# A change to a kernel

A Trainium2 kernel in raw Bass. Each change is traced through the code before it is run; then its result is given, and at the end why.

## The inputs

From the reference program:

~~~python
kernel_name = 'mk_prb_d4_jaxref_r8_78a222'
~~~

The reference program's inputs, by name, type and shape:

~~~text
L0_attn_x: float32 [2, 1024, 128]
L0_attn_Wq: float32 [128, 128]
L0_attn_bq: float32 [128]
L0_attn_Wdown: float32 [128, 32]
L0_attn_bdown: float32 [32]
L0_attn_Wup: float32 [32, 256]
L0_attn_bup: float32 [256]
L0_attn_Wout: float32 [128, 128]
L0_attn_bout: float32 [128]
L0_ffn_Ws: float32 [128, 8]
L0_ffn_bs: float32 [8]
L0_ffn_Wg: float32 [8, 128, 344]
L0_ffn_Wu: float32 [8, 128, 344]
L0_ffn_Wd: float32 [8, 344, 128]
L1_attn_W_in: float32 [128, 512]
L1_attn_conv_k: float32 [4, 128, 256]
L1_attn_conv_b: float32 [256]
L1_attn_W_x: float32 [256, 96]
L1_attn_W_dt: float32 [64, 256]
L1_attn_b_dt: float32 [256]
L1_attn_A_log: float32 [256, 16]
L1_attn_D: float32 [256]
L1_attn_W_out: float32 [256, 128]
L1_ffn_Wg: float32 [128, 16]
L1_ffn_w1: float32 [16, 128, 512]
L1_ffn_w2: float32 [16, 512, 128]
L2_attn_W_qkv: float32 [128, 384]
L2_attn_b_qkv: float32 [384]
L2_attn_W_proj: float32 [128, 128]
L2_attn_b_proj: float32 [128]
L2_ffn_gate_w: float32 [32, 128]
L2_ffn_w1: float32 [32, 128, 96]
L2_ffn_w3: float32 [32, 128, 96]
L2_ffn_w2: float32 [32, 96, 128]
L2_ffn_e_bias: float32 [32]
L3_attn_w_q: float32 [128, 1024]
L3_attn_w_k: float32 [128, 1024]
L3_attn_w_v: float32 [128, 1024]
L3_attn_w_o: float32 [1024, 128]
L3_ffn_hasher_w: float32 [32, 128]
L3_ffn_keys: float32 [32, 32]
L3_ffn_values_down: float32 [32, 128, 32]
L3_ffn_values_up: float32 [32, 32, 128]
L3_ffn_scale: float32 [1]
~~~

## The kernel

This version passes the check below. Parts that the changes do not touch are left out, as marked.

~~~python
from contextlib import ExitStack
import numpy as np
import concourse.bass as bass
from concourse import mybir
F32 = mybir.dt.float32
BF16 = mybir.dt.bfloat16
U32 = mybir.dt.uint32
ALU = mybir.AluOpType
ACT = mybir.ActivationFunctionType
AX = mybir.AxisListType
P = 128
D = 128
B = 2
T = 1024
NT = B * T
TILES = NT // P
CH = 512
# ... lines 18 to 22 left out
    def __init__(self, sem, base=0):
        self.sem, self.base, self.n = sem, base, 0
# ... lines 25 to 30 left out
class Tensors:
    pass
# ... lines 33 to 39 left out
    s.sb = lambda name, shape, dt=F32: s.ctx.enter_context(nc.sbuf_tensor(name + tag, shape, dt))
    def sem(name):
        handle = s.ctx.enter_context(nc.semaphore(name + tag))
        if g is not None:
            g.used.append(handle)
        return handle
    s.sem = sem
    s.used = []
    return s
def clear_semaphores(nc, semaphores):
    numbers = sorted(sem.num for sem in semaphores)
    with nc.Block() as block:
        @block.gpsimd
        def _(pool):
            while numbers:
                first = last = numbers.pop(0)
                while numbers and numbers[0] <= last + 1:
                    last = numbers.pop(0)
# ... lines 58 to 61 left out
        loaded = s.sem("setup_loaded")
# ... lines 63 to 74 left out
def residual_norm(nc, g, first, last):
    s = open_scope(nc, g)
    ps = g.ps
    with s.ctx:
# ... lines 79 to 82 left out
        xn = g.xn
        turned = s.sem("ln_turned")
# ... lines 85 to 107 left out
        def _(dve):
# ... lines 109 to 127 left out
            done.inc(nc.vector.reciprocal(rstd[:], std[:]))
            done.wait(dve)
            for i in range(TILES):
                op = nc.vector.tensor_scalar(xn[:, i, :], g.x[:, i, :], mv[:, i, 0:1], rstd[:, i:i + 1],
                                             ALU.subtract, ALU.mult)
                if i % 4 == 3:
                    op.then_inc(normed, 1)
            for q in range(0, 4, 2):
                dve.wait_ge(xturned, q + 1)
                nc.vector.tensor_copy(g.xnT[:, q * CH:(q + 1) * CH], ps[:, 4 + q, :]).then_inc(xcopied, 1)
            dve.wait_ge(xcopied, 4)
        @block.scalar
        def _(act):
            if last:
# ... lines 142 to 144 left out
            for q in range(1, 4, 2):
                act.wait_ge(xturned, q + 1)
                nc.scalar.copy(g.xnT[:, q * CH:(q + 1) * CH], ps[:, 4 + q, :]).then_inc(xcopied, 1)
def finish(nc, g, out):
    s = open_scope(nc, g)
    with s.ctx:
        stored = s.sem("x_stored")
        block = s.ctx.enter_context(nc.Block())
        @block.sync
        def _(sp):
# ... lines 155 to 163 stand in the diff
    wup = s.sb("wup", [32, 3, P])
    wdown = s.sb("wdown", [P, 32])
    bdown = s.sb("bdown", [32, 1])
    bias = s.sb("bias", [P, 5, P])
    cos = s.sb("cos", [P, T // P, HD])
# ... lines 169 to 201 stand in the diff
    outd = s.sem("hm_out")
# ... lines 203 to 337 stand in the diff
PARTS = 2
KT = T // P
def stage_heads(sp, nc, qk, Q, K, n, landed):
    b, h0 = n // 4, (n % 4) * 4
    for dst, which, terms in ((Q, 0, SPLIT_Q), (K, 1, SPLIT_K)):
        src = qk[which].rearrange("s (h j) n -> s j h n", j=HD)
        for t, part in enumerate(terms):
            sp.dma_start(dst[HD * t:HD * (t + 1), :, :],
                         src[part][:, bass.ds(h0, 4), bass.ds(b * T, T)]).then_inc(landed, 16)
def project_qkv(nc, g, qk, Vp, Q, K, landed, W, qscale, send):
    s = open_scope(nc, g)
    ps = g.ps
    with s.ctx:
        wqk = s.sb("wqk", [P, 2, P])
        bias = s.sb("qk_bias", [P, 2])
# ... lines 353 to 357 left out
        loaded = s.sem("qk_loaded")
# ... lines 359 to 369 left out
        def _(sp):
# ... lines 371 to 374 left out
            with sp.Fori(0, NCH) as c:
                for j in range(2):
                    sp.wait_ge(lo_done, c * 2 + (j + 1))
                    dst = qk[j].rearrange("s p n -> p s n")[:, :, bass.ds(c * CH, CH)]
# ... lines 379 to 428 left out
def column_softmax_attention(nc, g, qk, Vp, Q, K, landed, W, outT, part, transfer, ahead):
    s = open_scope(nc, g)
    ps = g.ps
    AV = 6
    UN = KT * QUAD
    RING = 3
    PR = 8
    with s.ctx:
# ... lines 437 to 439 left out
        total = s.sb("total", [P, PR])
        inv = s.sb("inv", [P, 2, QUAD])
# ... lines 442 to 451 left out
        invd = s.sem("ca_inverse")
# ... lines 453 to 516 left out
            def weigh(n, jt):
                pe.wait_ge(vd, n * KT + (jt + 1 + VDL))
                if jt == 0:
                    pe.wait_ge(oc, n)
                for half in range(2):
                    a, b = max(jt * P, half * CH), (half + 1) * CH
                    if a >= b:
                        continue
                    for h in range(QUAD):
                        mm = nc.tensor.matmul(ps[32 * h:32 * h + 32, AV + half, a % CH:CH], vdiv[:, jt % 2, h, :],
                                              probs[:, (jt * QUAD + h) % PR, a:b],
                                              start=(jt == 0), stop=(jt == (3 if half == 0 else KT - 1)))
                mm.then_inc(av, 1)
# ... lines 530 to 546 left out
            def exp(n, u):
                jt = u // QUAD
                act.wait_ge(mx, n * UN + (u + 1))
                if u % QUAD == 0:
                    act.wait_ge(av, n * KT + (jt - 1 + AVL))
                bank = 2 * (u % RING)
                src = ps[:, bank:bank + 2, :].rearrange("p b n -> p (b n)")[:, jt * P:T]
                nc.scalar.activation(probs[:, u % PR, jt * P:T], src, ACT.Exp, bias=negmax[:, u % PR:u % PR + 1],
                                     accum_out=total[:, u % PR:u % PR + 1]).then_inc(ex, 1)
# ... lines 556 to 601 left out
def route(nc, g, W, combT, experts, top, kind, prefetch, meanwhile=None):
    s = open_scope(nc, g)
    ps = g.ps
    E = experts
# ... lines 606 to 611 left out
        scale = s.sb("scale", [P, 1])
# ... lines 613 to 620 left out
        total = s.sb("total", [P, TILES])
        inv = s.sb("inv", [P, TILES])
        rest = s.sb("rest", [P, TILES, E])
        parts = s.sb("parts", [P, TILES, 3, E], BF16)
        loaded = s.sem("rt_loaded")
# ... lines 626 to 632 left out
        turned = s.sem("rt_turned")
# ... lines 634 to 638 left out
        ALL = 16 * len(tiles)
# ... lines 640 to 743 left out
def gated_experts(nc, g, W, experts, hidden, top, kind, gated=True, add=False, add_xn=False, beside=None, meanwhile=None):
# ... lines 745 to 747 left out
    ps = g.ps
    GB, UB, CB, OB = 0, 2, 4, 5
# ... lines 750 to 757 left out
        loaded = [s.sem(f"ge_loaded{k}") for k in range(pieces)]
# ... lines 759 to 774 left out
        summed = s.sem("ge_out_summed")
        side = beside(nc, g, s, W) if beside else None
# ... lines 777 to 876 left out
    ps = g.ps
# ... lines 878 to 880 left out
        xs = s.sb("xs", [P, G, B * PADT])
# ... lines 882 to 884 left out
        loaded, ALL = t.loaded, 16 * len(t.weights)
# ... lines 886 to 895 left out
        zeroed, table_cleared, sent = s.sem("si_zeroed"), s.sem("si_table_cleared"), g.rows_sent
# ... lines 897 to 994 left out
    ps = g.ps
# ... lines 996 to 1007 left out
        loaded = s.sem("ss_loaded")
# ... lines 1009 to 1015 left out
        summed = s.sem("ss_summed")
        ycopied = s.sem("ss_y_copied")
        gatedd = s.sem("ss_gated")
        outd = s.sem("ss_out")
        outc = s.sem("ss_out_copied")
# ... lines 1021 to 1146 left out
        t.loaded = s.sem("si_loaded")
# ... lines 1148 to 1165 left out
    ps = g.ps
# ... lines 1167 to 1174 left out
        less = s.sb("less", [P, TILES, ES])
# ... lines 1176 to 1183 left out
        place = s.sb("place", [P, TILES, ES])
        loc = s.sb("loc", [P, TILES])
        valid = s.sb("valid", [P, TILES])
        total = s.sb("total", [P, TILES])
        row = s.sb("row", [P, 4, TILES])
        loaded = s.sem("sr_loaded")
        product = s.sem("sr_logits")
        expd = s.sem("sr_exp")
# ... lines 1192 to 1196 left out
        ALL = 16 * len(tiles)
# ... lines 1198 to 1261 left out
    ps = g.ps
    HB, OB, TB = 0, 2, 4
    with s.ctx:
        rows = s.sb("rows", [P, ES, D])
# ... lines 1266 to 1272 left out
        turned = s.sem("se_turned")
        tcopied = s.sem("se_turned_copied")
# ... lines 1275 to 1277 left out
        expd, lnd, clipd, dud = s.sem("se_exp"), s.sem("se_ln"), s.sem("se_clipped"), s.sem("se_du")
# ... lines 1279 to 1369 left out
    ps = g.ps
    PB, TB, OB = 2, 4, 6
# ... lines 1372 to 1387 left out
        total = s.sb("total3", [P, UN])
        inv = s.sb("inv3", [P, UN])
# ... lines 1390 to 1396 left out
        MOVES = 16 * STRIDE * STRIDE
# ... lines 1398 to 1401 left out
        invd = s.sem("da_inverse")
# ... lines 1403 to 1445 left out
            def project(n, b, j, bank):
                which, c = PROJ[j]
                if j == 0:
                    pe.wait_ge(wloaded, (n // B) * 16 + 16)
                if which in "qk":
                    a = b * T + c * CH
                    mm = nc.tensor.matmul(ps[:, bank, :], w[:, "qk".index(which), :], xr[:, a:a + CH], start=True, stop=True)
                else:
                    for k in range(4):
                        rows = xr[:, b * T + (4 * c + k) * P:b * T + (4 * c + k + 1) * P]
                        mm = nc.tensor.matmul(ps[:, bank, k * P:(k + 1) * P], rows, w[:, 2, :], start=True, stop=True)
                mm.then_inc(projected, 1)
# ... lines 1458 to 1475 left out
            def turn(n, b, qt, h):
                u = 2 * qt + h
                pe.wait_ge(divd, n * UN + (u + 1))
                at_least(pe, ev_dve, n * UN + u)
                at_least(pe, ev_act, n * UN + u)
                for k in range(width(qt) // P):
                    bank, at = (TB, 0) if k == 0 else (TB + 1, k - 1)
                    mm = nc.tensor.transpose(ps[:, bank, at * P:(at + 1) * P], probs[qt % 2][h][:, k * P:(k + 1) * P], g.ident[:])
                mm.then_inc(tr, 1)
# ... lines 1485 to 1543 left out
            def exp(n, b, qt, h):
                u = 2 * qt + h
                m = width(qt)
                act.wait_ge(mxd, n * UN + (u + 1))
                at_least(act, tr, n * UN + (u - 3))
                nc.scalar.activation(probs[qt % 2][h][:, 0:m], masked[h][:, 0:m], ACT.Exp, bias=negmax[:, u:u + 1],
                                     accum_out=total[:, u:u + 1]).then_inc(ex, 1)
            def copy_turned(n, b, qt, h):
                act.wait_ge(tr, n * UN + (2 * qt + h + 1))
                at_least(act, av, n * KT + (qt - 1))
                c0, c1 = halves(qt)[0], halves(qt)[-1] + 1
                src = ps[:, TB + 1, 0:(c1 - c0) * P].rearrange("p (c r m) -> p c r m", r=STRIDE, m=RES)
                nc.scalar.copy(farT[h][:, c0:c1, :, qt, :], src).then_inc(ev_act, 1)
            def copy_out(n, b, half):
                act.wait_ge(av, n * KT + 4 * (half + 1))
                dst = outT[:, bass.ds(n // B, 1), b * T + half * CH:b * T + (half + 1) * CH].rearrange("p a n -> p (a n)")
                nc.scalar.copy(dst, ps[:, OB + half, :]).then_inc(oc, 1)
# ... lines 1561 to 1620 left out
            def copy_turned(n, b, qt, h):
                dve.wait_ge(tr, n * UN + (2 * qt + h + 1))
                at_least(dve, av, n * KT + (qt - 1))
                nc.vector.tensor_copy(ownT[qt % 2][h][:], ps[:, TB, 0:P]).then_inc(ev_dve, 1)
# ... lines 1625 to 1661 left out
def route_to_slots(nc, g, A, W, r, experts, top, kind, blocks, dispatch, prefetch, clear):
    s = open_scope(nc, g)
    ps = g.ps
    E, K = experts, top
    FILL = 1024
    MOST = NT // P
# ... lines 1668 to 1686 left out
        total = s.sb("total", [P, TILES])
# ... lines 1688 to 1690 left out
        place = s.sb("place", [P, TILES, E])
        rows = s.sb("rows", [P, K, TILES])
        steps = s.sb("steps", [P, MOST])
# ... lines 1694 to 1696 left out
        base = s.sb("base", [P, E])
        one = s.sb("one", [P, E])
        number = s.sb("number", [P, 1])
        before = s.sb("before", [P, E])
        owner = s.sb("owner", [P, 1])
        loaded = s.sem("rs_loaded")
# ... lines 1703 to 1710 left out
        turned = s.sem("rs_owner_turned")
# ... lines 1712 to 1825 left out
def block_experts(nc, g, r, w, wd, hidden, experts, blocks, dispatch, results):
    s = open_scope(nc, g)
    ps = g.ps
    XT, GU, AT, YB = 0, 1, 3, 4
    QUADS, SLOTS = blocks // 4, 4
    with s.ctx:
# ... lines 1832 to 1835 left out
        aT = s.sb("aT", [hidden, 4 * P])
        yo = s.sb("yo", [P, 2, 4, D])
        xl = [s.sem(f"be_rows_loaded{e}") for e in range(SLOTS)]
        turned = s.sem("be_rows_turned")
        tcopied = s.sem("be_rows_turned_copied")
# ... lines 1841 to 1846 left out
        ycopied = s.sem("be_out_copied")
# ... lines 1848 to 1851 left out
        rows = lambda table, n: table[n * 4 * P:(n + 1) * 4 * P, :].rearrange("(k p) d -> p k d", p=P)
# ... lines 1853 to 1915 left out
        def _(act):
            def copy_out(n):
                act.wait_ge(down, n + 1)
                if n >= 2:
                    act.wait_ge(ystored[n % 2], 16 * (n // 2))
                nc.scalar.copy(yo[:, n % 2].rearrange("p k d -> p (k d)"), ps[:, YB, :]).then_inc(ycopied, 1)
            for n in range(QUADS):
# ... lines 1923 to 1926 left out
                if n:
                    copy_out(n - 1)
            copy_out(QUADS - 1)
        @block.vector
        def _(dve):
            def copy_rows(n):
                dve.wait_ge(turned, n + 1)
                if n:
                    dve.wait_ge(up, n)
                nc.vector.tensor_copy(xT[:], ps[:, XT, :]).then_inc(tcopied, 1)
            copy_rows(0)
            for n in range(QUADS):
# ... lines 1939 to 1941 left out
                nc.vector.tensor_tensor(four(a), four(act_g), gu[:, :, :, hidden:2 * hidden], ALU.mult).then_inc(ad, 1)
# ... lines 1943 to 1947 left out
                nc.vector.tensor_copy(aT[:], ps[0:hidden, AT, :]).then_inc(acopied, 1)
def mix_and_experts(nc, g, r, W, w, wd, wloaded, hidden, experts, blocks, dispatch, results, sent, got, back):
    s = open_scope(nc, g)
    ps = g.ps
    GB, UB, XT, AT, YB = 0, 1, 2, 3, 4
    FT = -(-hidden // P)
    WIDE = FT * P
    size = lambda j: min(P, hidden - j * P)
    QUADS, SLOTS = blocks // 4, 4
# ... lines 1957 to 1965 stand in the diff
        a = s.sb("a", [P, 2, WIDE])
        aT = s.sb("aT", [P, 2, WIDE])
        yo = s.sb("yo", [P, 2, 4, D])
        xl = [s.sem(f"me_rows_loaded{e}") for e in range(SLOTS)]
        acleared = s.sem("me_hidden_cleared")
        turned = s.sem("me_rows_turned")
        tcopied = s.sem("me_rows_turned_copied")
# ... lines 1973 to 1978 left out
        ycopied = s.sem("me_out_copied")
        ystored = [s.sem(f"me_out_stored{e}") for e in range(2)]
# ... lines 1981 to 1992 stand in the diff
            for q in range(SLOTS):
                sp.dma_start(xb[:, q], rows(dispatch, q)).then_inc(xl[q], 16)
            for q in range(QUADS):
                if q + SLOTS < QUADS:
                    sp.wait_ge(turned, q + 1)
                    sp.dma_start(xb[:, q % SLOTS], rows(dispatch, q + SLOTS)).then_inc(xl[q % SLOTS], 16)
                sp.wait_ge(ycopied, q + 1)
                sp.dma_start(rows(results, q), yo[:, q % 2]).then_inc(ystored[q % 2], 16)
# ... lines 2001 to 2003 left out
        def _(pool):
            nc.gpsimd.memset(a[:, :, hidden:WIDE], 0.0).then_inc(acleared, 1)
            def fetch(first, last):
                for e in range(2):
                    pool.wait_ge(ystored[e], 16 * QUADS // 2)
                for n in range(first, last):
                    k, i = n // TILES, n % TILES
                    turn, half = n // GROUP // 2, n // GROUP % 2
                    if n % GROUP == 0 and turn:
# ... lines 2013 to 2032 stand in the diff
            def load_owners(q):
                owners[q] = nc.values_load_multi_w_load_instructions(r.owner[0:1, 4 * q:4 * q + 4], engines=[mybir.EngineType.PE],
                                                                     min_val=0, max_val=experts - 1)[1]
            def turn_rows(q):
                pe.wait_ge(xl[q % SLOTS], 16 * (q // SLOTS + 1))
                if q:
                    pe.wait_ge(tcopied, q)
                for k in range(4):
                    mm = nc.tensor.transpose(ps[:, XT, k * P:(k + 1) * P], xb[:, q % SLOTS, k], g.ident[:])
                mm.then_inc(turned, 1)
            def up_proj(n):
                q, k = n // 4, n % 4
                pe.wait_ge(tcopied, q + 1)
# ... lines 2046 to 2049 left out
                nc.tensor.matmul(ps[:, GB, 0:hidden], rowsT, w[:, 0, bass.ds(e * hidden, hidden)], start=True, stop=True).then_inc(up, 1)
                nc.tensor.matmul(ps[:, UB, 0:hidden], rowsT, w[:, 1, bass.ds(e * hidden, hidden)], start=True, stop=True).then_inc(up, 1)
            def turn_hidden(n):
# ... lines 2053 to 2055 left out
                for j in range(FT):
                    mm = nc.tensor.transpose(ps[:, AT, j * P:(j + 1) * P], a[:, n % 2, j * P:(j + 1) * P], g.ident[:])
                mm.then_inc(aturned, 1)
# ... lines 2059 to 2069 stand in the diff
            def work(n):
                q, k = n // 4, n % 4
                if n == 0:
                    pe.wait_ge(acleared, 1)
                    load_owners(0)
                    turn_rows(0)
                    up_proj(0)
                turn_hidden(n)
                if n + 1 < blocks:
                    up_proj(n + 1)
                down_proj(n)
# ... lines 2081 to 2092 stand in the diff
                act.wait_ge(up, 2 * n + 1)
                if n >= 2:
                    act.wait_ge(ad, n - 1)
                nc.scalar.activation(act_g[:, n % 2, :], ps[:, GB, 0:hidden], ACT.Silu).then_inc(silud, 1)
            def work(n):
                q, k = n // 4, n % 4
                if n == 0:
                    silu(0)
                act.wait_ge(aturned, n + 1)
                if n >= 2:
                    act.wait_ge(down, n - 1)
                nc.scalar.copy(aT[:, n % 2, :], ps[:, AT, 0:WIDE]).then_inc(acopied, 1)
                if n + 1 < blocks:
                    silu(n + 1)
                if k == 3:
# ... lines 2108 to 2120 stand in the diff
                dve.wait_ge(up, 2 * n + 2)
                dve.wait_ge(silud, n + 1)
                if n == 0:
# ... lines 2124 to 2126 left out
                nc.vector.tensor_tensor(a[:, n % 2, 0:hidden], act_g[:, n % 2, :], ps[:, UB, 0:hidden], ALU.mult).then_inc(ad, 1)
            def copy_rows(q):
                dve.wait_ge(turned, q + 1)
                if q >= 2:
                    dve.wait_ge(up, 2 * 4 * (q - 1))
                nc.vector.tensor_copy(xT[:, q % 2, :], ps[:, XT, :]).then_inc(tcopied, 1)
            def work(n):
                q, k = n // 4, n % 4
                if n == 0:
                    copy_rows(0)
                    multiply(0)
                if n + 1 < blocks:
# ... lines 2139 to 2150 stand in the diff
                for i in range(TILES):
                    if k:
                        dve.wait_ge(added, (k - 1) * TILES + i + 1)
# ... lines 2154 to 2160 stand in the diff
        added = s.sem("pc_added")
        block = s.ctx.enter_context(nc.Block())
        @block.tensor
# ... lines 2164 to 2169 left out
        def _(dve):
            for half in range(2):
                dve.wait_ge(got[half], 16 * top * TILES // 2)
            for k in range(top):
                for i in range(TILES):
                    if k:
                        dve.wait_ge(added, (k - 1) * TILES + i + 1)
                    nc.vector.scalar_tensor_tensor(g.x[:, i, :], back[:, k * TILES + i, :], r.weight[:, k, i:i + 1], g.x[:, i, :],
                                                   ALU.mult, ALU.add).then_inc(added, 1)
            dve.wait_ge(added, top * TILES)
def output_projection(nc, g, s, W, outT, terms, by_residue=False):
    OPB, OPN = 1, 3
    ps = g.ps
    wo = s.sb("op_weights", [P, terms, P])
    bo = s.sb("op_bias", [P, 1]) if "bout" in W else None
    loaded = s.sem("op_loaded")
    product = s.sem("op_product")
    stored = s.sem("op_stored")
    ALL = 32 if bo else 16
    def sync(sp):
        sp.dma_start(wo[:], W["wout"]).then_inc(loaded, 16)
        if bo:
            sp.dma_start(bo[:], W["bout"]).then_inc(loaded, 16)
    def tensor(pe):
        pe.wait_ge(loaded, ALL)
        for c in range(NCH):
            if c >= OPN:
                pe.wait_ge(stored, c - OPN + 1)
            for q in range(terms):
                mm = nc.tensor.matmul(ps[:, OPB + c % OPN, :], wo[:, q, :], outT[:, q, c * CH:(c + 1) * CH],
                                      start=(q == 0), stop=(q == terms - 1))
            mm.then_inc(product, 1)
    def scalar(act):
        act.wait_ge(loaded, ALL)
        for c in range(NCH):
            act.wait_ge(product, c + 1)
            dst, src = g.branchT[:, c * CH:(c + 1) * CH], ps[:, OPB + c % OPN, :]
            if by_residue:
                dst = dst.rearrange("p (t m r) -> p t r m", r=STRIDE, m=RES)
                src = src.rearrange("p (t r m) -> p t r m", r=STRIDE, m=RES)
            if bo:
                nc.scalar.activation(dst, src, ACT.Identity, bias=bo[:]).then_inc(stored, 1)
            else:
                nc.scalar.copy(dst, src).then_inc(stored, 1)
        act.wait_ge(stored, NCH)
    steps = Tensors()
    steps.sync, steps.tensor, steps.scalar = sync, tensor, scalar
    return steps
def program(nc, A, out, scratch, layers=(0, 1, 2, 3)):
    g = open_scope(nc)
    with g.ctx:
        g.x = g.sb("x", [P, TILES, D])
        g.xn = g.sb("xn", [P, TILES, D])
        g.xnT = g.sb("xnT", [P, NT])
        g.branchT = g.sb("branchT", [P, NT])
        g.ident = g.sb("ident", [P, P])
        g.identb = g.sb("identb", [P, P], BF16)
        g.ps = g.ctx.enter_context(nc.psum_tensor("ps", [P, 8, CH], F32))
# ... lines 2228 to 2231 left out
        dispatch0 = nc.dram_tensor("dispatch0", (BLOCKS0 * P, D), F32, kind="Internal").ap()
        results0 = nc.dram_tensor("results0", (BLOCKS0 * P, D), F32, kind="Internal").ap()
        g.rows2_sent = [g.sem(f"rows2_sent{e}") for e in range(2)]
        g.rows2_back = [g.sem(f"rows2_back{e}") for e in range(2)]
        dispatch2 = nc.dram_tensor("dispatch2", (BLOCKS2 * P, D), F32, kind="Internal").ap()
        results2 = nc.dram_tensor("results2", (BLOCKS2 * P, D), F32, kind="Internal").ap()
# ... lines 2238 to 2249 left out
def layer0(nc, g, A, scratch):
    W = weights(A, 0)
    EXPERTS, TOP, HIDDEN = 8, 2, 344
    FT = -(-HIDDEN // P)
    dispatch, results = scratch["dispatch0"], scratch["results0"]
# ... lines 2255 to 2257 left out
        r.slot = s.sb("slot", [P, TOP, TILES], U32)
# ... lines 2259 to 2283 left out
def layer2(nc, g, A, scratch):
    W = weights(A, 2)
    EXPERTS, TOP, HIDDEN = 32, 4, 96
    dispatch, results = scratch["dispatch2"], scratch["results2"]
    s = open_scope(nc, g)
    r = Tensors()
    with s.ctx:
        r.slot = s.sb("slot", [P, TOP, TILES], U32)
# ... lines 2292 to 2294 left out
        sent, got = g.rows2_sent, g.rows2_back
        GROUP = 8
        MOVES = TOP * TILES
# ... lines 2298 to 2315 left out
        with ss.ctx:
            Vp = ss.sb("Vp", [P, TILES, P])
            Q = [ss.sb(f"Q{i}", [P, QUAD, T], BF16) for i in range(2)]
            K = [ss.sb(f"K{i}", [P, QUAD, T], BF16) for i in range(2)]
# ... lines 2320 to 2345 left out
            def fetch(pool, step):
                for n in range(2 * step, 2 * step + 2) if step is not None else []:
                    k, i = n // TILES, n % TILES
                    turn, half = n // GROUP // 2, n // GROUP % 2
                    if n % GROUP == 0 and turn:
                        pool.wait_ge(got[half], 16 * GROUP * turn)
                    nc.gpsimd.indirect_dma_start(back[:, n, :], None, results,
                                                 bass.IndirectOffsetOnAxis(ap=r.slot[:, k, i:i + 1], axis=0)).then_inc(got[half], 16)
# ... lines 2354 to 2356 left out
    W = weights(A, 3)
# ... lines 2358 to 2362 left out
        gated_experts(nc, g, W, experts=32, hidden=32, top=4, kind="keys", gated=False, add=True, add_xn=True,
                      meanwhile=projection)
# ... lines 2365 to 2375 left out
    inv = (1.0 / 10000.0 ** (np.arange(0, 8, 2, dtype=f) / f(8))).astype(f)
    freqs = np.arange(T, dtype=f)[:, None] * inv[None, :]
    rows = lambda a: a.astype(f).reshape(T // P, P, 8).transpose(1, 0, 2)
# ... lines 2379 to 2387 left out
    half = lambda v: v.reshape(G, P).T
# ... lines 2389 to 2461 left out
    scratch = {"qk": nc.dram_tensor("qk_parts", (2, 3, P, NT), BF16, kind="Internal").ap(),
               "dispatch": nc.dram_tensor("dispatch", (DUMP + NT, D), F32, kind="Internal").ap(),
               "expert_out": nc.dram_tensor("expert_out", (DUMP, D), F32, kind="Internal").ap()}
# ... lines 2465 to 2473 left out
~~~

## The check

Each version is built for the chip and then run in the instruction-level simulator with its race detector on. The run must end, and the outputs must be finite and agree with the reference within bounds. A version can fail by a data race, a semaphore race, a deadlock, NaN or inf, wrong values, a read of memory that it has not written, or a refusal by the build. The simulator fills memory that was never written with NaN and refuses most reads of bytes that still belong to an earlier tile.

## Change 1, to the kernel above

~~~diff
--- before.py
+++ after.py
@@ -155,9 +155,9 @@
             sp.dma_start(out.rearrange("(i p) d -> p i d", p=P), g.x[:]).then_inc(stored, 16)
             sp.wait_ge(stored, 16)
 HEADS, HD = 16, 8
-PAIR_STEPS = 11
-def head_mixing(nc, g, s, W):
-    QB, KB = 6, 7
+LATE = 10
+def head_mixing(nc, g, s, W, late):
+    QB, KB, OB = 6, 7, 5
     ps = g.ps
     scale = float(HD) ** -0.5
     wq = s.sb("wq", [P, 2, P])
@@ -169,33 +169,37 @@
     sin = s.sb("sin", [P, T // P, HD])
     wout = s.sb("wout", [P, P])
     bout = s.sb("bout", [P, 1])
-    xs = s.sb("xs", [P, 2, P])
     lat = s.sb("lat", [32, 2, P])
-    proj = s.sb("proj", [P, 2, 5, P])
+    proj = s.sb("proj", [P, 3, 5, P])
     rc = s.sb("rc", [P, 2, 2, P])
     rs = s.sb("rs", [P, 2, 2, P])
     qk = s.sb("qk", [P, 2, 2, P])
-    prod = s.sb("prod", [P, 2, HEADS, HEADS, HD])
-    att = s.sb("att", [P, 2, HEADS, HEADS])
-    top = s.sb("top", [P, 2, HEADS])
+    prod = s.sb("prod", [P, HEADS, HEADS, HD])
+    weighed = s.sb("weighed", [P, 2, HEADS, HEADS * HD])
+    att = s.sb("att", [P, HEADS, HEADS])
+    top = s.sb("top", [P, HEADS])
     less = s.sb("less", [P, 2, HEADS, HEADS])
     prob = s.sb("prob", [P, 2, HEADS, HEADS])
-    total = s.sb("total", [P, 2, HEADS])
-    inv = s.sb("inv", [P, 2, HEADS])
-    mixed = s.sb("mixed", [P, 2, HEADS, HD])
+    total = s.sb("total", [P, HEADS])
+    inv = s.sb("inv", [P, HEADS])
+    mixed = s.sb("mixed", [P, HEADS, HD])
     norm = s.sb("norm", [P, 2, P])
     oT = s.sb("oT", [P, 2, P])
     loaded = s.sem("hm_loaded")
-    staged = s.sem("hm_x_staged")
     latd = s.sem("hm_latent")
     latc = s.sem("hm_latent_copied")
     projd = s.sem("hm_projected")
     biased = s.sem("hm_biased")
-    roped = s.sem("hm_roped")
-    multp = s.sem("hm_scores_product")
-    vec = s.sem("hm_vector_steps")
+    partd, roped = [s.sem(f"hm_rotated_parts_{e}") for e in ("pool", "dve")], [s.sem(f"hm_roped_{e}") for e in ("pool", "dve")]
+    multd = s.sem("hm_scores_product")
+    attd = s.sem("hm_scores")
+    topd = s.sem("hm_top")
+    totald = s.sem("hm_total")
+    invd = s.sem("hm_inverse")
+    lessd = s.sem("hm_less")
     expd = s.sem("hm_exp")
     wmp = s.sem("hm_weigh_product")
+    summed = s.sem("hm_weighed_summed")
     normd = s.sem("hm_normal")
     turned = s.sem("hm_turned")
     tcopied = s.sem("hm_turned_copied")
@@ -203,135 +207,124 @@
     outc = s.sem("hm_out_copied")
     tiles = dict(wq=wq, wup=wup, wdown=wdown, bdown=bdown, bias=bias, cos=cos, sin=sin, wout=wout, bout=bout)
     ALL = 16 * len(tiles)
-    VS = 14
     def sync(sp):
         for n, t in tiles.items():
             sp.dma_start(t[:], W[n]).then_inc(loaded, 16)
         sp.wait_ge(loaded, ALL)
-    def scalar(act, i, step, late):
-        if (step, late) in ((0, False), (1, False)):
-            e = step
-            act.wait_ge(projd, i * 2 + e)
-            nc.scalar.copy(xs[:, e, :], g.xnT[:, bass.ds((i * 2 + e) * P, P)]).then_inc(staged, 1)
-        if (step, late) in ((0, True), (2, False)):
-            e = step // 2
-            act.wait_ge(latd, i * 2 + e + 1)
-            nc.scalar.activation(lat[:, e, :], ps[0:32, KB, 384:512], ACT.Identity, bias=bdown[:]).then_inc(latc, 1)
-        if (step, late) in ((4, True), (6, True)):
-            e = (step - 4) // 2
-            act.wait_ge(vec, i * VS + 4 * (e + 1))
-            act.wait_ge(wmp, i * 2)
-            nc.scalar.activation(prob[:, e], less[:, e], ACT.Exp, scale=scale).then_inc(expd, 1)
-        if (step, late) in ((9, False), (10, False)):
-            e = step - 9
-            act.wait_ge(turned, i * 2 + e + 1)
-            nc.scalar.copy(oT[:, e, :], ps[:, KB, 0:P]).then_inc(tcopied, 1)
-        if (step, late) in ((9, True), (10, True)):
-            e = step - 9
-            act.wait_ge(outd, i * 2 + e + 1)
-            nc.scalar.activation(g.branchT[:, bass.ds((i * 2 + e) * P, P)], ps[:, QB, 384:512], ACT.Identity,
-                                 bias=bout[:]).then_inc(outc, 1)
-    def tensor(pe, i, step, late):
-        if (step, late) in ((0, False), (1, True)):
-            e = step
-            pe.wait_ge(staged, i * 2 + e + 1)
-            pe.wait_ge(biased, i * 2 + e)
-            if e == 0:
-                pe.wait_ge(outc, i * 2)
-            nc.tensor.matmul(ps[0:32, KB, 384:512], wdown[:], xs[:, e, :], start=True, stop=True).then_inc(latd, 1)
-            nc.tensor.matmul(ps[:, QB, 0:256], xs[:, e, :], wq[:].rearrange("p a n -> p (a n)"), start=True, stop=True)
-        if (step, late) in ((0, True), (2, True)):
-            e = step // 2
-            pe.wait_ge(latc, i * 2 + e + 1)
-            nc.tensor.matmul(ps[:, KB, 0:384], lat[:, e, :], wup[:].rearrange("p a n -> p (a n)"),
-                             start=True, stop=True).then_inc(projd, 1)
-        if (step, late) in ((9, False), (10, False)):
-            e = step - 9
-            pe.wait_ge(normd, i * 2 + e + 1)
-            nc.tensor.transpose(ps[:, KB, 0:P], norm[:, e, :], g.ident[:]).then_inc(turned, 1)
-        if (step, late) in ((9, True), (10, True)):
-            e = step - 9
-            pe.wait_ge(tcopied, i * 2 + e + 1)
-            pe.wait_ge(outc, i * 2 + e)
-            nc.tensor.matmul(ps[:, QB, 384:512], wout[:], oT[:, e, :], start=True, stop=True).then_inc(outd, 1)
-    def scores_product(e):
-        q = qk[:, e, 0, :].rearrange("p (h d) -> p h d", d=HD)[:, :, None, :].to_broadcast([P, HEADS, HEADS, HD])
-        k = qk[:, e, 1, :].rearrange("p (g d) -> p g d", d=HD)[:, None, :, :].to_broadcast([P, HEADS, HEADS, HD])
-        return nc.vector.tensor_tensor(prod[:, e], q, k, ALU.mult)
-    def weigh_product(e):
-        a = prob[:, e, :, None, :].to_broadcast([P, HEADS, HD, HEADS])
-        v = proj[:, e, 4, :].rearrange("p (g d) -> p d g", d=HD)[:, None, :, :].to_broadcast([P, HEADS, HD, HEADS])
-        dst = prod[:, e].rearrange("p h g d -> p h (g d)").rearrange("p h (d g) -> p h d g", g=HEADS)
-        return nc.gpsimd.tensor_tensor(dst, a, v, ALU.mult)
-    def rotate(pool, i):
-        if i == 0:
+    def heads(a):
+        return a.rearrange("p (h d) -> p h d", d=HD)
+    def latent(pe, t):
+        if t:
+            pe.wait_ge(biased, t)
+        rows = g.xnT[:, t * P:(t + 1) * P]
+        nc.tensor.matmul(ps[0:32, KB, 384:512], wdown[:], rows, start=True, stop=True).then_inc(latd, 1)
+        nc.tensor.matmul(ps[:, QB, 0:256], rows, wq[:].rearrange("p a n -> p (a n)"), start=True, stop=True)
+    def project(pe, t):
+        pe.wait_ge(latc, t + 1)
+        nc.tensor.matmul(ps[:, KB, 0:384], lat[:, t % 2, :], wup[:].rearrange("p a n -> p (a n)"),
+                         start=True, stop=True).then_inc(projd, 1)
+    def turn(pe, t):
+        pe.wait_ge(normd, t + 1)
+        if t:
+            pe.wait_ge(outc, t)
+        nc.tensor.transpose(ps[:, OB, 0:P], norm[:, t % 2, :], g.ident[:]).then_inc(turned, 1)
+    def out(pe, t):
+        pe.wait_ge(tcopied, t + 1)
+        nc.tensor.matmul(ps[:, OB, P:2 * P], wout[:], oT[:, t % 2, :], start=True, stop=True).then_inc(outd, 1)
+    def copy_latent(act, t):
+        act.wait_ge(latd, t + 1)
+        nc.scalar.activation(lat[:, t % 2, :], ps[0:32, KB, 384:512], ACT.Identity, bias=bdown[:]).then_inc(latc, 1)
+    def exp(act, t):
+        act.wait_ge(lessd, t + 1)
+        if t >= 2:
+            act.wait_ge(wmp, t - 1)
+        nc.scalar.activation(prob[:, t % 2], less[:, t % 2], ACT.Exp, scale=scale).then_inc(expd, 1)
+    def copy_turned(act, t):
+        act.wait_ge(turned, t + 1)
+        nc.scalar.copy(oT[:, t % 2, :], ps[:, OB, 0:P]).then_inc(tcopied, 1)
+    def copy_out(act, t):
+        act.wait_ge(outd, t + 1)
+        nc.scalar.activation(g.branchT[:, t * P:(t + 1) * P], ps[:, OB, P:2 * P], ACT.Identity, bias=bout[:]).then_inc(outc, 1)
+    def rotate(engine, ops, who, done, t):
+        engine.wait_ge(biased, t + 1)
+        if t >= 2:
+            engine.wait_ge(multd, t - 1)
+        where = t % (T // P)
+        c = cos[:, where:where + 1, :].to_broadcast([P, HEADS, HD])
+        sn = sin[:, where:where + 1, :].to_broadcast([P, HEADS, HD])
+        for j in range(2):
+            ops.tensor_tensor(heads(rc[:, t % 2, j, :]), heads(proj[:, t % 3, 2 * j, :]), c, ALU.mult)
+            last = ops.tensor_tensor(heads(rs[:, t % 2, j, :]), heads(proj[:, t % 3, 2 * j + 1, :]), sn, ALU.mult)
+        last.then_inc(partd[who], 1)
+        engine.wait_ge(partd[who], done + 1)
+        ops.tensor_tensor(qk[:, t % 2], rc[:, t % 2], rs[:, t % 2], ALU.add).then_inc(roped[who], 1)
+    def rotate_pool(pool, t):
+        if t == 0:
             pool.wait_ge(loaded, ALL)
-        for e in range(2):
-            n = (i * 2 + e) * 2
-            pool.wait_ge(biased, i * 2 + e + 1)
-            where = (i * 2 + e) % (T // P)
-            c = cos[:, where:where + 1, :].to_broadcast([P, HEADS, HD])
-            sn = sin[:, where:where + 1, :].to_broadcast([P, HEADS, HD])
-            v = lambda t: t.rearrange("p (h d) -> p h d", d=HD)
-            for j in range(2):
-                nc.gpsimd.tensor_tensor(v(rc[:, e, j, :]), v(proj[:, e, 2 * j, :]), c, ALU.mult)
-                last = nc.gpsimd.tensor_tensor(v(rs[:, e, j, :]), v(proj[:, e, 2 * j + 1, :]), sn, ALU.mult)
-            last.then_inc(roped, 1)
-            pool.wait_ge(roped, n + 1)
-            if i:
-                pool.wait_ge(multp, i * 2 + e - 1)
-            nc.gpsimd.tensor_tensor(qk[:, e], rc[:, e], rs[:, e], ALU.add).then_inc(roped, 1)
-    def weigh(pool, i):
-        for e in range(2):
-            pool.wait_ge(expd, i * 2 + e + 1)
-            weigh_product(e).then_inc(wmp, 1)
-    def add_bias(dve, i, e):
-        dve.wait_ge(projd, i * 2 + e + 1)
-        dve.wait_ge(wmp, i * 2)
-        nc.vector.tensor_tensor(proj[:, e, 0:2, :], ps[:, QB, 0:256].rearrange("p (a n) -> p a n", a=2), bias[:, 0:2, :], ALU.add)
-        nc.vector.tensor_tensor(proj[:, e, 2:5, :], ps[:, KB, 0:384].rearrange("p (a n) -> p a n", a=3), bias[:, 2:5, :],
+        if t < late:
+            rotate(pool, nc.gpsimd, 0, t, t)
+    def weigh(pool, t):
+        pool.wait_ge(expd, t + 1)
+        if t >= 2:
+            pool.wait_ge(summed, t - 1)
+        a = prob[:, t % 2, :, None, :].to_broadcast([P, HEADS, HD, HEADS])
+        v = proj[:, t % 3, 4, :].rearrange("p (g d) -> p d g", d=HD)[:, None, :, :].to_broadcast([P, HEADS, HD, HEADS])
+        nc.gpsimd.tensor_tensor(weighed[:, t % 2].rearrange("p h (d g) -> p h d g", g=HEADS), a, v, ALU.mult).then_inc(wmp, 1)
+    def add_bias(dve, t):
+        dve.wait_ge(projd, t + 1)
+        if t >= 3:
+            dve.wait_ge(wmp, t - 2)
+        nc.vector.tensor_tensor(proj[:, t % 3, 0:2, :], ps[:, QB, 0:256].rearrange("p (a n) -> p a n", a=2), bias[:, 0:2, :], ALU.add)
+        nc.vector.tensor_tensor(proj[:, t % 3, 2:5, :], ps[:, KB, 0:384].rearrange("p (a n) -> p a n", a=3), bias[:, 2:5, :],
                                 ALU.add).then_inc(biased, 1)
-    def vector(dve, i, step, late):
-        base = i * VS
-        for e in range(2):
-            n = base + 4 * e
-            if (step, late) == (2 * e, True):
-                add_bias(dve, i, e)
-            if (step, late) == (3 + 2 * e, False):
-                dve.wait_ge(roped, (i * 2 + e + 1) * 2)
-                dve.wait_ge(vec, base)
-                scores_product(e).then_inc(multp, 1)
-            if (step, late) == (3 + 2 * e, True):
-                dve.wait_ge(multp, i * 2 + e + 1)
-                nc.vector.tensor_reduce(att[:, e].rearrange("p h g -> p (h g)"), prod[:, e].rearrange("p h g d -> p (h g) d"),
-                                        AX.X, ALU.add).then_inc(vec, 1)
-            if (step, late) == (4 + 2 * e, False):
-                dve.wait_ge(vec, n + 1)
-                nc.vector.tensor_reduce(top[:, e], att[:, e], AX.X, ALU.max).then_inc(vec, 1)
-                dve.wait_ge(vec, n + 2)
-                nc.vector.tensor_tensor(less[:, e], att[:, e], top[:, e, :, None].to_broadcast([P, HEADS, HEADS]),
-                                        ALU.subtract).then_inc(vec, 2)
-        for e in range(2):
-            n = base + 8 + 3 * e
-            if (step, late) == (6 + 2 * e, True):
-                dve.wait_ge(expd, i * 2 + e + 1)
-                nc.vector.tensor_reduce(total[:, e], prob[:, e], AX.X, ALU.add).then_inc(vec, 1)
-            if (step, late) == (7 + 2 * e, True):
-                dve.wait_ge(vec, n + 1)
-                nc.vector.reciprocal(inv[:, e], total[:, e]).then_inc(vec, 1)
-                dve.wait_ge(wmp, i * 2 + e + 1)
-                nc.vector.tensor_reduce(mixed[:, e].rearrange("p h d -> p (h d)"),
-                                        prod[:, e].rearrange("p h g d -> p h (g d)").rearrange("p h (d g) -> p (h d) g", g=HEADS),
-                                        AX.X, ALU.add).then_inc(vec, 1)
-            if (step, late) == (8 + 2 * e, False):
-                dve.wait_ge(vec, n + 3)
-                dve.wait_ge(turned, i * 2)
-                nc.vector.tensor_tensor(norm[:, e, :].rearrange("p (h d) -> p h d", d=HD), mixed[:, e],
-                                        inv[:, e, :, None].to_broadcast([P, HEADS, HD]), ALU.mult).then_inc(normd, 1)
-    steps = Tensors()
-    steps.sync, steps.tensor, steps.scalar, steps.vector, steps.rotate, steps.weigh = sync, tensor, scalar, vector, rotate, weigh
-    steps.loaded, steps.all_loaded, steps.out_copied = loaded, ALL, outc
-    return steps
+        if t >= late:
+            rotate(dve, nc.vector, 1, t - late, t)
+    def scores(dve, t):
+        dve.wait_ge(roped[t >= late], t - late + 1 if t >= late else t + 1)
+        if t:
+            dve.wait_ge(attd, t)
+        q = heads(qk[:, t % 2, 0, :])[:, :, None, :].to_broadcast([P, HEADS, HEADS, HD])
+        k = heads(qk[:, t % 2, 1, :])[:, None, :, :].to_broadcast([P, HEADS, HEADS, HD])
+        nc.vector.tensor_tensor(prod[:], q, k, ALU.mult).then_inc(multd, 1)
+    def sum_scores(dve, t):
+        dve.wait_ge(multd, t + 1)
+        if t:
+            dve.wait_ge(lessd, t)
+        nc.vector.tensor_reduce(att[:].rearrange("p h g -> p (h g)"), prod[:].rearrange("p h g d -> p (h g) d"),
+                                AX.X, ALU.add).then_inc(attd, 1)
+    def subtract_top(dve, t):
+        dve.wait_ge(attd, t + 1)
+        nc.vector.tensor_reduce(top[:], att[:], AX.X, ALU.max).then_inc(topd, 1)
+        dve.wait_ge(topd, t + 1)
+        if t >= 2:
+            dve.wait_ge(expd, t - 1)
+        nc.vector.tensor_tensor(less[:, t % 2], att[:], top[:, :, None].to_broadcast([P, HEADS, HEADS]),
+                                ALU.subtract).then_inc(lessd, 1)
+    def sum_weighed(dve, t):
+        dve.wait_ge(expd, t + 1)
+        nc.vector.tensor_reduce(total[:], prob[:, t % 2], AX.X, ALU.add).then_inc(totald, 1)
+        dve.wait_ge(totald, t + 1)
+        if t:
+            dve.wait_ge(normd, t)
+        nc.vector.reciprocal(inv[:], total[:]).then_inc(invd, 1)
+        dve.wait_ge(wmp, t + 1)
+        nc.vector.tensor_reduce(mixed[:].rearrange("p h d -> p (h d)"),
+                                weighed[:, t % 2].rearrange("p h (d g) -> p (h d) g", g=HEADS), AX.X, ALU.add).then_inc(summed, 1)
+    def normalise(dve, t):
+        dve.wait_ge(summed, t + 1)
+        dve.wait_ge(invd, t + 1)
+        if t >= 2:
+            dve.wait_ge(turned, t - 1)
+        nc.vector.tensor_tensor(heads(norm[:, t % 2, :]), mixed[:], inv[:, :, None].to_broadcast([P, HEADS, HD]),
+                                ALU.mult).then_inc(normd, 1)
+    m = Tensors()
+    m.sync, m.loaded, m.all_loaded, m.out_copied = sync, loaded, ALL, outc
+    m.latent, m.project, m.turn, m.out = latent, project, turn, out
+    m.copy_latent, m.exp, m.copy_turned, m.copy_out = copy_latent, exp, copy_turned, copy_out
+    m.rotate, m.weigh = rotate_pool, weigh
+    m.add_bias, m.scores, m.sum_scores, m.subtract_top, m.sum_weighed, m.normalise = (
+        add_bias, scores, sum_scores, subtract_top, sum_weighed, normalise)
+    return m
 STACK = HD * len(SPLIT_Q)
 QUAD = 4
 STEPS = B * HEADS // QUAD
@@ -1957,9 +1950,9 @@
     TOP = 2
     MOVES = TOP * TILES
     GROUP = 8
-    BEGIN, END = 6, 72
+    PLACES, BEGIN = 5, 1
     with s.ctx:
-        side = head_mixing(nc, g, s, W)
+        mix = head_mixing(nc, g, s, W, LATE)
         xb = s.sb("xb", [P, SLOTS, 4, D])
         xT = s.sb("xT", [P, 2, 4 * P])
         act_g = s.sb("act_g", [P, 2, hidden])
@@ -1981,12 +1974,11 @@
         added = s.sem("me_added")
         block = s.ctx.enter_context(nc.Block())
         rows = lambda table, n: table[n * 4 * P:(n + 1) * 4 * P, :].rearrange("(k p) d -> p k d", p=P)
-        at_step = [[] for _ in range(8 * PAIR_STEPS)]
-        for n in range(blocks):
-            at_step[BEGIN + n * (END - BEGIN) // blocks].append(n)
+        blocks_at = lambda t, place: [n for n in [(t - BEGIN) * PLACES + place] if t >= BEGIN and n < blocks]
+        last_with_blocks = BEGIN + -(-blocks // PLACES)
         @block.sync
         def _(sp):
-            side.sync(sp)
+            mix.sync(sp)
             sp.wait_ge(wloaded[0], 16 * wloaded[1])
             for half in range(2):
                 sp.wait_ge(sent[half], 16 * MOVES // 2)
@@ -2013,20 +2005,23 @@
                         pool.wait_ge(got[half], 16 * GROUP * turn)
                     nc.gpsimd.indirect_dma_start(back[:, n, :], None, results,
                                                  bass.IndirectOffsetOnAxis(ap=r.slot[:, k, i:i + 1], axis=0)).then_inc(got[half], 16)
-            for i in range(TILES // 2):
-                side.rotate(pool, i)
-                if i == 0:
-                    for n in range(MOVES):
-                        tile, k = n // TOP, n % TOP
-                        turn, half = n // GROUP // 2, n // GROUP % 2
-                        if n % GROUP == 0 and turn:
-                            pool.wait_ge(sent[half], 16 * GROUP * turn)
-                        nc.gpsimd.indirect_dma_start(dispatch, bass.IndirectOffsetOnAxis(ap=r.slot[:, k, tile:tile + 1], axis=0),
-                                                     g.xn[:, tile, :], None).then_inc(sent[half], 16)
-                if i == TILES // 2 - 1:
-                    fetch(0, MOVES // 2)
-                side.weigh(pool, i)
-            fetch(MOVES // 2, MOVES)
+            mix.rotate(pool, 0)
+            for n in range(MOVES):
+                tile, k = n // TOP, n % TOP
+                turn, half = n // GROUP // 2, n // GROUP % 2
+                if n % GROUP == 0 and turn:
+                    pool.wait_ge(sent[half], 16 * GROUP * turn)
+                nc.gpsimd.indirect_dma_start(dispatch, bass.IndirectOffsetOnAxis(ap=r.slot[:, k, tile:tile + 1], axis=0),
+                                             g.xn[:, tile, :], None).then_inc(sent[half], 16)
+            fetched = 0
+            for t in range(TILES):
+                if t + 1 < TILES:
+                    mix.rotate(pool, t + 1)
+                mix.weigh(pool, t)
+                if t > last_with_blocks:
+                    until = MOVES if t == TILES - 1 else MOVES * (t - last_with_blocks) // (TILES - 1 - last_with_blocks)
+                    fetch(fetched, until)
+                    fetched = until
         @block.tensor
         def _(pe):
             owners = {}
@@ -2059,11 +2054,11 @@
             def down_proj(n):
                 q, k = n // 4, n % 4
                 pe.wait_ge(acopied, n + 1)
-                if k == 0 and q >= 2:
-                    pe.wait_ge(ycopied, q - 1)
+                if k == 0 and q:
+                    pe.wait_ge(ycopied, q)
                 e = owners[q][k]
                 for j in range(FT):
-                    mm = nc.tensor.matmul(ps[:, YB + q % 2, k * P:(k + 1) * P], aT[0:size(j), n % 2, j * P:(j + 1) * P],
+                    mm = nc.tensor.matmul(ps[:, YB, k * P:(k + 1) * P], aT[0:size(j), n % 2, j * P:(j + 1) * P],
                                           wd[0:size(j), j, bass.ds(e, 1), :].rearrange("h a d -> h (a d)"),
                                           start=(j == 0), stop=(j == FT - 1))
                 mm.then_inc(down, 1)
@@ -2081,12 +2076,24 @@
                 if k == 1 and q + 1 < QUADS:
                     load_owners(q + 1)
                     turn_rows(q + 1)
-            pe.wait_ge(side.loaded, side.all_loaded)
-            for t in range(8 * PAIR_STEPS):
-                side.tensor(pe, t // PAIR_STEPS, t % PAIR_STEPS, False)
-                for n in at_step[t]:
+            pe.wait_ge(mix.loaded, mix.all_loaded)
+            for t in range(2):
+                mix.latent(pe, t)
+                mix.project(pe, t)
+            for t in range(TILES + 2):
+                if 2 <= t:
+                    mix.turn(pe, t - 2)
+                if t + 2 < TILES:
+                    mix.latent(pe, t + 2)
+                for n in blocks_at(t, 0):
                     work(n)
-                side.tensor(pe, t // PAIR_STEPS, t % PAIR_STEPS, True)
+                if t + 2 < TILES:
+                    mix.project(pe, t + 2)
+                if 2 <= t:
+                    mix.out(pe, t - 2)
+                for place in range(1, PLACES):
+                    for n in blocks_at(t, place):
+                        work(n)
         @block.scalar
         def _(act):
             def silu(n):
@@ -2108,13 +2115,26 @@
                     act.wait_ge(down, n + 1)
                     if q >= 2:
                         act.wait_ge(ystored[q % 2], 16 * (q // 2))
-                    nc.scalar.copy(yo[:, q % 2].rearrange("p k d -> p (k d)"), ps[:, YB + q % 2, :]).then_inc(ycopied, 1)
-            act.wait_ge(side.loaded, side.all_loaded)
-            for t in range(8 * PAIR_STEPS):
-                side.scalar(act, t // PAIR_STEPS, t % PAIR_STEPS, False)
-                for n in at_step[t]:
+                    nc.scalar.copy(yo[:, q % 2].rearrange("p k d -> p (k d)"), ps[:, YB, :]).then_inc(ycopied, 1)
+            act.wait_ge(mix.loaded, mix.all_loaded)
+            for t in range(2):
+                mix.copy_latent(act, t)
+            for t in range(TILES + 2):
+                if 2 <= t:
+                    mix.copy_turned(act, t - 2)
+                if t + 2 < TILES:
+                    mix.copy_latent(act, t + 2)
+                for n in blocks_at(t, 0):
                     work(n)
-                side.scalar(act, t // PAIR_STEPS, t % PAIR_STEPS, True)
+                if 2 <= t:
+                    mix.copy_out(act, t - 2)
+                for place in range(1, 4):
+                    for n in blocks_at(t, place):
+                        work(n)
+                if t < TILES:
+                    mix.exp(act, t)
+                for n in blocks_at(t, 4):
+                    work(n)
         @block.vector
         def _(dve):
             def multiply(n):
@@ -2139,12 +2159,31 @@
                     multiply(n + 1)
                 if k == 1 and q + 1 < QUADS:
                     copy_rows(q + 1)
-            dve.wait_ge(side.loaded, side.all_loaded)
-            for t in range(8 * PAIR_STEPS):
-                side.vector(dve, t // PAIR_STEPS, t % PAIR_STEPS, False)
-                for n in at_step[t]:
+            dve.wait_ge(mix.loaded, mix.all_loaded)
+            mix.add_bias(dve, 0)
+            for t in range(TILES + 1):
+                if t + 1 < TILES:
+                    mix.add_bias(dve, t + 1)
+                for n in blocks_at(t, 0):
                     work(n)
-                side.vector(dve, t // PAIR_STEPS, t % PAIR_STEPS, True)
+                if t < TILES:
+                    mix.scores(dve, t)
+                for n in blocks_at(t, 1):
+                    work(n)
+                if t < TILES:
+                    mix.sum_scores(dve, t)
+                for n in blocks_at(t, 2):
+                    work(n)
+                if t < TILES:
+                    mix.subtract_top(dve, t)
+                for n in blocks_at(t, 3):
+                    work(n)
+                if t:
+                    mix.sum_weighed(dve, t - 1)
+                for n in blocks_at(t, 4):
+                    work(n)
+                if t:
+                    mix.normalise(dve, t - 1)
             for half in range(2):
                 dve.wait_ge(got[half], 16 * MOVES // 2)
             for k in range(TOP):
@@ -2154,7 +2193,7 @@
                     nc.vector.scalar_tensor_tensor(g.x[:, i, :], back[:, k * TILES + i, :], r.weight[:, k, i:i + 1], g.x[:, i, :],
                                                    ALU.mult, ALU.add).then_inc(added, 1)
             dve.wait_ge(added, TOP * TILES)
-            dve.wait_ge(side.out_copied, TILES)
+            dve.wait_ge(mix.out_copied, TILES)
 def project_and_combine(nc, g, r, back, projection, got, top):
     s = open_scope(nc, g)
     with s.ctx:
~~~

### Trace

1. Hunks in order.
   - `PAIR_STEPS` gives way to `LATE = 10`, and `head_mixing` gains `late` and PSUM bank `OB = 5` beside 6 and 7.
   - Buffers: `xs` goes, `proj` gets three slots, `prod`, `att`, `top`, `total`, `inv` and `mixed` become single, and `weighed` is new.
   - Semaphores: `staged`, `roped`, `multp` and `vec` are replaced by one per step, with `partd` and `roped` as pairs.
   - The step functions are rewritten per tile t.
   - `mix_and_experts` gets `PLACES, BEGIN = 5, 1`, `blocks_at`, and new loops on Pool, PE, ACT and DVE. `YB` becomes one bank.
   - The final wait moves to `mix.out_copied`.

2. Banks. Experts use 0, 1, 2, 3 and now only 4; mixing uses 5, 6 and 7. Is the single `YB` guarded? `down_proj` at k == 0 does `pe.wait_ge(ycopied, q)`. For q = 1 that is the copy of quad 0, and for q = 5 the copies of quads 0..4. Within a quad, ACT reads only after `down, n + 1` at k == 3. Bank 4 is safe and bank 5 is free of expert traffic.

3. Banks 6 and 7. `latent(t)` waits `biased, t`, so `add_bias(t-1)` has read both banks. Only its first matmul increments `latd`. The QB matmul has no increment, but `project(t)` follows on PE and increments `projd`; the Trainium skill's TensorE page states that matmuls start and complete in program order. `add_bias` waits `projd, t + 1`, so it sees QB too. ACT reads KB 384:512 after `latd` while PE writes only bank 6; PE returns to KB after `latc, t + 1`. No two engines meet.

4. Bank 5. `turn(t)` waits `normd, t + 1` and `outc, t`; `copy_turned` waits `turned`; `out` waits `tcopied, t + 1`; `copy_out` waits `outd`. It is a strict PE, ACT, PE, ACT chain. `oT[:, t % 2]` was read by `out(t-2)`, finished by `outc, t`. `norm[:, t % 2]` is guarded by `turned, t - 1`. `lat[:, t % 2]` was read by `project(t-2)`, finished before `biased, t`.

5. With `xs` removed, who writes the new operand? `g.xnT` is written in full by `residual_norm`: q = 0, 2 on DVE and 1, 3 on ACT, with `dve.wait_ge(xcopied, 4)`, in an earlier block. The slice [128, 128] serves as stationary and moving operand, as `xs[:, e, :]` did. The removed `staged` waits have no leftover reader in the printed lines.

6. `proj[:, t % 3]`: `add_bias(3)` rewrites slot 0. It waits `wmp, 1`, so `weigh(0)` is done. Must `rotate(0)` also be done? `weigh(0)` waited `expd`, which needed `lessd`, `attd`, `multd` and `roped` of tile 0. The chain covers it. The same holds at t = 8 (`wmp, 6`) and t = 15 (`wmp, 13`).

7. `rc`, `rs`, `qk` at t % 2. `rotate(2)` waits `multd, 1`: `scores(0)` has read `qk` slot 0, and it waited for the add that read `rc` and `rs`. Does the handover at t = 10 break this? DVE writes slot 0 last used by Pool's tile 8; DVE itself passed `roped[0]` ≥ 9 in `scores(8)`. Counts: Pool's `done` is t, so `partd[0]` ≥ t+1. DVE's is t-10, so tile 10 waits `partd[1]` ≥ 1 and `scores(10)` waits `roped[1]` ≥ 1; tile 15 waits 6 on each. Each semaphore has one incrementing engine, so no count can be met by the wrong one. Pool's two dependent steps are split by `engine.wait_ge(partd[who], done + 1)`, which the GPSIMD page would want if cores differed.

8. Single buffers on DVE. The skill warns that the DRAIN does not make a same-engine read-after-write safe, so each needs a semaphore.
   - `prod`: written after `attd, t`, read after `multd, t + 1`.
   - `att`: written after `lessd, t`, read after `attd, t + 1`.
   - `top`: read after `topd, t + 1`; its rewrite follows `lessd, t`, already passed in `sum_scores(t)`.
   - `total`: read after `totald`; its rewrite follows `normalise(t-1)`, which waited `invd, t`.
   - `inv` and `mixed`: written after `normd, t`, read after `invd` and `summed`.

   All pairs have a wait.

9. Cross-engine pairs. `less[:, t % 2]` waits `expd, t - 1`. `prob[:, t % 2]` has two readers: `weigh(t-2)` is guarded by `wmp, t - 1`. The other is the `total` reduction of t-2, which looks unguarded. DVE issues `sum_weighed(t-2)` in trip t-1 and waits `totald` there, before `subtract_top(t)` in trip t; `exp(t)` waits `lessd, t + 1`. Ordered. `weighed[:, t % 2]` waits `summed, t - 1`.

10. Deadlock over the start. PE: latent 0, project 0, latent 1 (`biased, 1`), project 1. DVE's `add_bias(0)` precedes its loop and supplies it; ACT supplies two latents. Trip 0: PE `latent(2)` needs `biased, 2` from DVE's `add_bias(1)`, whose `projd, 2` is from the prologue. Pool's `rotate(0)` needs only `biased, 1`, then dispatch runs, so block 0 at trip 1 gets its rows.

11. Middle trip t = 6. PE `turn(4)` needs `normalise(4)`, in DVE trip 5. DVE `add_bias(7)` needs `project(7)`, in PE trip 5. `scores(6)` needs Pool `rotate(6)`, done in Pool trip 5 before `weigh(5)`. `sum_weighed(5)` needs `exp(5)` in ACT trip 5. ACT's `exp(6)` between places 3 and 4 needs `subtract_top(6)`, which sits after place 2 on DVE. PE's place 4 needs ACT's place 4, thus `exp(6)`, which relies only on earlier places. `down_proj` at k == 0 needs `ycopied` from the previous block's ACT work. No edge runs backwards.

12. Last trips. PE and ACT run t to 17, finishing `turn(15)` and `copy_out(15)`; DVE runs to 16, finishing `normalise(15)`. `out_copied` reaches 16 = `TILES`. The value of `blocks` is not printed; the old schedule does not show it either. With 4096 rows in 128-row blocks plus one spare per each of 8 experts it would be about 40, giving `last_with_blocks` = 9 and fetches from t = 10: 5, 10, 16, 21, 26, 32. Fetch waits `ystored`, fed by SP from blocks that precede; meanwhile Pool has no rotation left, since tiles from 10 up are on DVE. `fetch` keeps the same n order, so `got[half]` ≥ 128 at n = 16 still means all prior moves of that half.

13. Operands. All SBUF starts are partition 0; GpSimd touches SBUF only; PSUM reads are one input per VectorE instruction. Each slot of `weighed` is [P, 16, 128], viewed (d g) with g = 16, and reduced as (h d) g with the same layout. The broadcasts keep the old shapes.

14. Space. Changes per partition: -1024 (`xs`), +2560 (`proj`), -8192 + 16384 (`prod`, `weighed`), -1024, -192, -512, so about +8000 bytes. The printed tensors plus estimated expert weights (22016 + 12288) and `back` (16384) come near 165 KiB, well below the 208 KiB the SBUF page gives. Semaphores grow by seven; the total held is in unseen lines.

15. Weighing. No fault was met. The riskiest new access is `exp` overwriting `prob[:, t % 2]` while DVE may sum it, closed by `act.wait_ge(lessd, t + 1)` with the `totald` wait ahead of it on DVE. Unseen lines leave a small doubt over `blocks` and the semaphore total. The forecast is a pass.

Verdict before the run: it passes the check (chance of passing: 88 in 100).

### Result

The version passed the check. It also gave the right result on a Trainium2 chip.

## Why change 1 passed

A near version failed with a semaphore race:

~~~text
SemaphoreRace: DVE (I-3914) increments semaphore 137:hm_rotated_parts_5 from 10 to 11 and is not ordered after Pool (I-636)'s wait for it >= 10, which can be met by Pool (I-634) (incremented it to 10) and also by this update: on hardware the wait may pass after either.
~~~

From that version to this one:

~~~diff
--- before.py
+++ after.py
@@ -191,6 +191,5 @@
     projd = s.sem("hm_projected")
     biased = s.sem("hm_biased")
-    turnedrc = s.sem("hm_rotated_parts")
-    roped = s.sem("hm_roped")
+    partd, roped = [s.sem(f"hm_rotated_parts_{e}") for e in ("pool", "dve")], [s.sem(f"hm_roped_{e}") for e in ("pool", "dve")]
     multd = s.sem("hm_scores_product")
     attd = s.sem("hm_scores")
@@ -247,5 +246,5 @@
         act.wait_ge(outd, t + 1)
         nc.scalar.activation(g.branchT[:, t * P:(t + 1) * P], ps[:, OB, P:2 * P], ACT.Identity, bias=bout[:]).then_inc(outc, 1)
-    def rotate(engine, ops, t):
+    def rotate(engine, ops, who, done, t):
         engine.wait_ge(biased, t + 1)
         if t >= 2:
@@ -257,12 +256,12 @@
             ops.tensor_tensor(heads(rc[:, t % 2, j, :]), heads(proj[:, t % 3, 2 * j, :]), c, ALU.mult)
             last = ops.tensor_tensor(heads(rs[:, t % 2, j, :]), heads(proj[:, t % 3, 2 * j + 1, :]), sn, ALU.mult)
-        last.then_inc(turnedrc, 1)
-        engine.wait_ge(turnedrc, t + 1)
-        ops.tensor_tensor(qk[:, t % 2], rc[:, t % 2], rs[:, t % 2], ALU.add).then_inc(roped, 1)
+        last.then_inc(partd[who], 1)
+        engine.wait_ge(partd[who], done + 1)
+        ops.tensor_tensor(qk[:, t % 2], rc[:, t % 2], rs[:, t % 2], ALU.add).then_inc(roped[who], 1)
     def rotate_pool(pool, t):
         if t == 0:
             pool.wait_ge(loaded, ALL)
         if t < late:
-            rotate(pool, nc.gpsimd, t)
+            rotate(pool, nc.gpsimd, 0, t, t)
     def weigh(pool, t):
         pool.wait_ge(expd, t + 1)
@@ -280,7 +279,7 @@
                                 ALU.add).then_inc(biased, 1)
         if t >= late:
-            rotate(dve, nc.vector, t)
+            rotate(dve, nc.vector, 1, t - late, t)
     def scores(dve, t):
-        dve.wait_ge(roped, t + 1)
+        dve.wait_ge(roped[t >= late], t - late + 1 if t >= late else t + 1)
         if t:
             dve.wait_ge(attd, t)
~~~

The weakest place is the handover at `late` = 10, where `rotate` moves from Pool to DVE. DVE issues `rotate` for tile 10 inside `add_bias(dve, 10)`, in trip 9, ahead of `scores(dve, 9)`. Its waits there (`projd`, `wmp, 8`, `biased, 11`, `multd, 9`) show only that Pool's earlier tiles are done. None covers Pool's tile 9.

The near version counted both engines on one `turnedrc`. Pool's tile 9 waits for 10, its own tenth increment (I-634 in the message), while DVE's tile 10 adds another (I-3914, 10 to 11), unordered with that wait. With nine Pool counts plus DVE's, Pool's add could pass on the wrong increment.

The shared `roped` had the same shape: `scores(9)` waiting for 10 could likely be met by DVE's tile 10 while Pool's tile 9 add was unfinished (not run).

The rule, taken from the message, is that a wait must not be reachable by an increment, other than those it counts on, that is ordered neither after it nor after the increments it counts on. Here `last.then_inc(partd[who], 1)`, `engine.wait_ge(partd[who], done + 1)` and `dve.wait_ge(roped[t >= late], t - late + 1 if t >= late else t + 1)` keep it: each semaphore has one incrementing engine, and DVE counts from `t - late`.

The trace in hindsight. Step 7 decided it: one incrementing engine per semaphore, with counts of 1 to 6 on DVE for tiles 10 to 15.

Step 3 is false in "PE writes only bank 6": between `latent` and `project` PE also runs `blocks_at(t, 0)` work, which writes expert banks among 0 to 4; bank 7 stays untouched, so the closure holds. Step 10 is false in "needs only `biased, 1`": `rotate_pool` at t = 0 also waits `loaded, ALL`.

Steps 12 and 14 rested on left-out lines or a guess: about 40 blocks, near 165 KiB, and the semaphore total. The build and run settle that space and semaphores suffice and that the schedule ends; they do not print those numbers.

To carry over. When a step that counts on a semaphore is handed from one engine to another partway through a loop, check whether the new engine's first increment is ordered after every wait for the old engine's counts, or after the increments those waits count on; if neither, add that order or give each engine its own semaphore and its own count.
